# A change to a kernel

A Trainium2 kernel in raw Bass. Each change is traced through the code before it is run; then its result is given, and at the end why.

## The inputs

From the reference program:

~~~python
kernel_name = 'mk_conv_preact_d4_conv_nchw128_r4_27c86f'
~~~

The reference program's inputs, by name, type and shape:

~~~text
x: float32 [2, 32, 64, 64]
L0_conv_mean_table: float32 [16, 16, 32]
L0_conv_std_table: float32 [16, 16, 32]
L0_conv_weight: float32 [1, 32, 1, 1]
L0_conv_bias: float32 [1, 32, 1, 1]
L1_conv_gn_weight: float32 [32]
L1_conv_gn_bias: float32 [32]
L1_conv_w1: float32 [64, 32]
L1_conv_b1: float32 [64]
L1_conv_w2: float32 [32, 64]
L1_conv_b2: float32 [32]
L2_conv_ln_w: float32 [32]
L2_conv_ln_b: float32 [32]
L2_conv_W_in: float32 [128, 32]
L2_conv_conv_w: float32 [64, 4]
L2_conv_conv_b: float32 [64]
L2_conv_W_xproj: float32 [34, 64]
L2_conv_W_dt: float32 [64, 2]
L2_conv_b_dt: float32 [64]
L2_conv_A_log: float32 [64, 16]
L2_conv_D: float32 [64]
L2_conv_W_out: float32 [32, 64]
L3_conv_weight: float32 [32, 288]
L3_conv_offset_w: float32 [18, 32, 3, 3]
L3_conv_mask_w: float32 [9, 32, 3, 3]
~~~

## The kernel

This version passes the check below. Parts that the changes do not touch are left out, as marked.

~~~python
import concourse.bass as bass
import numpy as np
from concourse import mybir
from contextlib import ExitStack
F32 = mybir.dt.float32
BF16 = mybir.dt.bfloat16
U32 = mybir.dt.uint32
ALU = mybir.AluOpType
ACT = mybir.ActivationFunctionType
AX = mybir.AxisListType
P = 128
B, C, H, W = 2, 32, 64, 64
L = H * W
HALF = L // 2
BANK = 512
WP = W + 2
DI = 64
DS = 16
PAIRS = DS // 2
CHUNK = 1024
NCHUNK = L // CHUNK
TAPS = 9
SLOTS = 5
GROUPS = L // P
QUARTER = L // 4
GN_EPS = 1e-5
ROUND = 12582912.0
(M_IDENT, M_OWN, M_PRE, M_PAIR, M_CENTER, M_MEAN, M_LAP, M_DOWN, M_UPR, M_UP, M_UP0, M_PICKB) = range(12)
# ... lines 29 to 35 left out
W_ONE = 0
W_TWO = W_ONE + 2 * 128
# ... lines 38 to 40 left out
W_BC = W_INZ + 128
W_DTA = W_BC + 96
W_DTB = W_DTA + 64
W_OUT = W_DTB + 128
W_SUM = W_OUT + 32
W_OFF = W_SUM + 128
W_L3 = W_OFF + 3 * 32
NW = W_L3 + 4 * 32
class Chain:
    def __init__(self, sem):
        self.sem, self.n, self.loop = sem, 0, 0
    def __call__(self, engine, ins):
        ins.then_inc(self.sem, 1)
        self.n += 1
        engine.wait_ge(self.sem, self.loop + self.n)
# ... lines 56 to 60 left out
def build(nc, x, mats, vecs, wts, bic, anchors, base, sel, out):
    ctx = ExitStack()
    with ctx:
# ... lines 64 to 70 left out
        wt = sb("wt", [P, NW])
        PS = ctx.enter_context(nc.psum_tensor("PS", [P, 8, BANK], F32))
        def M(k, rows=slice(0, P), cols=slice(0, P)):
            return mat[rows, k, cols]
# ... lines 75 to 78 left out
        vchain = Chain(sem("dve_own"))
        def banks(first, n, rows=slice(0, P)):
            return PS[rows, first:first + n, :].rearrange("p b n -> p (b n)")
        def tell(engine, ins, signal, n=1):
            ins.then_inc(signal, 1)
            engine.wait_ge(signal, n)
# ... lines 85 to 93 left out
        def gn_bank_stats(v, q, rows=slice(0, P)):
            vchain(v, nc.vector.bn_stats(st6[rows, q, :], X[rows, q * BANK:(q + 1) * BANK]))
        def gn_partition_stats(v, rows=slice(0, P), banks_done=False):
# ... lines 97 to 103 left out
        def variance(v, n, eps, rows=slice(0, P)):
# ... lines 105 to 108 left out
        with ExitStack() as stage:
            bicubic = stage.enter_context(nc.sbuf_tensor("bicubic", [P, HALF], F32))
            patch = stage.enter_context(nc.sbuf_tensor("patch", [64, 2, 32], F32))
            LMS = stage.enter_context(nc.sbuf_tensor("LMS", [P, 2, P], F32))
            D = stage.enter_context(nc.sbuf_tensor("D", [P, 2, 3], F32))
# ... lines 114 to 121 left out
            with nc.Block() as block:
                @block.sync
                def _(sp):
                    for b in range(B):
                        for h in range(2):
                            q = 2 * b + h
                            sp.dma_start(X[32 * q:32 * q + 32, :], x_half[b, h]).then_inc(x_in, 16)
                    sp.dma_start(bicubic[0:64, :], bic).then_inc(bic_in, 16)
                    sp.dma_start(wt[:, :], wts).then_inc(rest_in, 16)
                    sp.wait_ge(rest_in, 16)
# ... lines 132 to 147 left out
                def _(pe):
# ... lines 149 to 151 left out
                    nc.tensor.matmul(PS[:, 0, 2:4], M(M_PRE), S2[:, :], start=True, stop=True).then_inc(totals0, 1)
                    pe.wait_ge(d_ready, 1)
                    for s in range(2):
                        last = nc.tensor.transpose(PS[0:3, 1, s * P:s * P + P], D[:, s, :], ident)
                    last.then_inc(dt_done, 1)
# ... lines 157 to 159 left out
                    for n in range(4):
                        for s in range(2):
                            last = nc.tensor.matmul(PS[:, 4 * s + n, :], LMS[:, s, :], bicubic[:, n * BANK:(n + 1) * BANK],
                                                    start=True, stop=True)
                        last.then_inc(maps_done, 1)
                @block.vector
                def _(v):
# ... lines 167 to 188 left out
                    nc.vector.tensor_tensor(D[:, 0, 2:3], D[:, 0, 2:3], mrs[:, 0:1], ALU.add).then_inc(d_ready, 1)
# ... lines 190 to 192 left out
                    for n in range(4):
                        cols = slice(n * BANK, (n + 1) * BANK)
# ... lines 195 to 199 left out
        with ExitStack() as stage:
# ... lines 201 to 218 left out
            VD = tile("VD", [P, 3, WP])
# ... lines 220 to 236 left out
            BELOW = ((1, WP, -1), (1, W + 1, 0), (0, W + 1, 1))
            def below_product(engine, j):
                lo, hi, dx = BELOW[j]
# ... lines 240 to 247 left out
            with nc.Block() as block:
# ... lines 249 to 273 left out
                def _(v):
# ... lines 275 to 285 left out
                    nc.vector.scalar_tensor_tensor(gn2[:, 1:2], gn2[:, 0:1], gn2[:, 0:1], gn2[:, 2:3],
                                                   ALU.mult, ALU.add).then_inc(S["gn_stats"], 1)
# ... lines 288 to 310 left out
                    for n, j in enumerate((1, 0, 2)):
                        lo, hi, dx = BELOW[j]
# ... lines 313 to 336 left out
                    for dx in (-1, 0, 1):
                        lo, hi = 1 + dx, W + 1 + dx
# ... lines 339 to 343 left out
                    for dx in (-1, 0, 1):
                        lo, hi = 1 + dx, W + 1 + dx
# ... lines 346 to 348 left out
                    for k in range(TAPS):
                        last = nc.vector.memset(rank[:, k, :], float(TAPS - 1 - k))
# ... lines 351 to 366 left out
                    for n, (neighbours, slots) in enumerate(SUMS):
                        if 0 in slots and n:
                            v.wait_ge(S["prod_free"], 1)
                        for k, slot in zip(neighbours, slots):
                            last = weighted(nc.vector, k, slot)
                        if len(slots) > 1:
                            vchain(v, last)
                            last = pair_sum(nc.vector, *slots)
                        last.then_inc(S["prod_ready"], 1)
# ... lines 376 to 379 left out
                    for n in range(4):
                        cols = slice(n * BANK, (n + 1) * BANK)
# ... lines 382 to 389 left out
                def _(act):
# ... lines 391 to 398 left out
                    for j, dst in enumerate((GD, GU)):
                        act.wait_ge(S["shift_done"], j + 1)
# ... lines 401 to 411 left out
                def _(pe):
                    pe.wait_ge(S["stats1"], 1)
                    nc.tensor.matmul(PS[:, 0, 0:2], M(M_OWN), S2[:, :], start=True, stop=True).then_inc(S["totals1"], 1)
                    pe.wait_ge(S["gn_stats"], 1)
                    nc.tensor.matmul(PS[:, 7, 0:2], M(M_PAIR), gn2[:, 0:2], start=True, stop=True).then_inc(S["gn_totals"], 1)
                    pe.wait_ge(S["gr_ready"], 1)
                    flat = GR[:, :, :].rearrange("p x c -> p (x c)")
                    def shift_rows(k):
                        for n in range(5):
                            hi = min((n + 1) * BANK, WP * C)
                            last = nc.tensor.matmul(PS[:, n, 0:hi - n * BANK], M(k), flat[:, n * BANK:hi], start=True, stop=True)
                        last.then_inc(S["shift_done"], 1)
                    shift_rows(M_DOWN)
                    pe.wait_ge(S["lap_in"], 1)
                    nc.tensor.matmul(PS[:, 6, 0:W], M(M_LAP), avg[:, 1:W + 1], start=True, stop=True).then_inc(S["lap_done"], 1)
# ... lines 427 to 429 left out
                    for dx in (-1, 0, 1):
                        o = PS[:, 5, (1 + dx) * W:(2 + dx) * W]
                        nc.tensor.matmul(o, M(M_UP), VD[:, 1 - dx, 1 + dx:1 + dx + W], start=True, stop=False)
                        last = nc.tensor.matmul(o, M(M_UP0), VD[:, 1 + dx, 1:W + 1], start=False, stop=True)
                    last.then_inc(S["dm_done"], 1)
# ... lines 435 to 438 left out
                    nc.tensor.matmul(PS[:, 6, WP:2 * WP], M(M_DOWN), rn[:, 1, :], start=True, stop=True).then_inc(S["rn_shift_done"], 1)
                    pe.wait_ge(S["mmT_ready"], 1)
                    nc.tensor.transpose(PS[0:2, 7, 0:2], mmT[:, :], M(M_IDENT, slice(0, 2), slice(0, 2))).then_inc(S["mmB_done"], 1)
                    pe.wait_ge(S["mmB_ready"], 1)
                    nc.tensor.matmul(PS[:, 7, 0:2], M(M_PICKB, slice(0, B)), mmB[:, :], start=True, stop=True).then_inc(S["rng_done"], 1)
# ... lines 444 to 446 left out
                    for t, slot in enumerate(order):
# ... lines 448 to 451 left out
                        for n in range(4):
                            last = nc.tensor.matmul(PS[:, n, :], ident,
                                                    prod[:, slot, 0:W, :].rearrange("p x c -> p (x c)")[:, n * BANK:(n + 1) * BANK],
                                                    start=(t == 0), stop=(t == len(order) - 1))
                        last.then_inc(S["prod_free"] if t < len(order) - 1 else S["agg_done"], 1)
                    def ffn_out(m):
                        n, r = m // 2, m % 2
                        pe.wait_ge(S["h_ready"], m + 1)
                        last = nc.tensor.matmul(PS[64 * r:64 * r + 64, n, :], wt[:, W_TWO:W_TWO + 64],
                                                hid[:, r, n * BANK:(n + 1) * BANK], start=True, stop=True)
                        if r == 1:
                            last.then_inc(S["f_psum"], 1)
# ... lines 464 to 475 left out
        UZ = sb("UZ", [P, 2 * L])
        u = UZ[:, 0:L]
        zy = UZ[:, L:2 * L]
# ... lines 479 to 486 left out
        def load_tokens(engine, b, h, shifts):
            q = 2 * b + h
            for j in shifts:
                first = h * HALF + 3 - j
                n = min(HALF, L - first)
                engine.dma_start(XN[32 * j:32 * j + 32, b, first:first + n], g[32 * q:32 * q + 32, 0:n]).then_inc(xn_in[b][h], 16)
        with ExitStack() as stage:
            sq = stage.enter_context(nc.sbuf_tensor("ln_sq", [P, HALF], F32))
# ... lines 495 to 498 left out
            with nc.Block() as block:
                @block.sync
                def _(sp):
                    sp.dma_start(selw[:, :], sel).then_inc(S["sel_in"], 16)
                    sp.wait_ge(S["zeroed"], 1)
                    sp.wait_ge(S["xn_ready"], 4)
                    load_tokens(sp, 0, 0, (0, 1))
                @block.tensor
                def _(pe):
                    nc.tensor.matmul(PS[0:DI, 4, 0:P], wt[0:2, W_DTA:W_DTA + DI], wt[0:2, W_DTB:W_DTB + P],
                                     start=True, stop=True).then_inc(S["dt_psum"], 1)
                    pe.wait_ge(S["stats"], 1)
                    nc.tensor.matmul(PS[:, 0, 0:2], M(M_OWN), S2[:, :], start=True, stop=True).then_inc(S["totals"], 1)
                    pe.wait_ge(S["g_ready"], 1)
# ... lines 513 to 521 left out
                def _(act):
                    nc.scalar.activation(negA[:, :], V(V_A, PAIRS), ACT.Exp).then_inc(S["expA_done"], 1)
                    act.wait_ge(S["sqrt_go"], 1)
                    nc.scalar.activation(std[:, 0:1], std[:, 0:1], ACT.Sqrt).then_inc(S["sqrt_done"], 1)
                    part = lambda n: sq[:, n * BANK:(n + 1) * BANK]
                    for n in range(4):
                        act.wait_ge(S["centered"], n + 1)
                        nc.scalar.activation(part(n), PS[:, n, :], ACT.Square).then_inc(S["squared"], 1)
                    for n in range(4):
                        act.wait_ge(S["var_done"], n + 1)
                        nc.scalar.activation(part(n), PS[:, 4 + n, :], ACT.Ln, bias=V(V_EPS)).then_inc(S["std_done"], 1)
                    for n in range(4):
                        act.wait_ge(S["std_done"], n + 1)
                        nc.scalar.activation(part(n), part(n), ACT.Exp, scale=-0.5).then_inc(S["rstd_done"], 1)
                    act.wait_ge(S["zeroed"], 1)
# ... lines 537 to 539 left out
                def _(v):
                    gn_partition_stats(v, banks_done=True).then_inc(S["stats"], 1)
                    v.wait_ge(S["totals"], 1)
                    vchain(v, nc.vector.tensor_copy(tot[:, 0:2], PS[:, 0, 0:2]))
                    variance(v, 1, GN_EPS).then_inc(S["sqrt_go"], 1)
                    v.wait_ge(S["sqrt_done"], 1)
                    vchain(v, nc.vector.reciprocal(rstd[:, 0:1], std[:, 0:1]))
                    vchain(v, nc.vector.scalar_tensor_tensor(nmrs[:, :], tot[:, 0:1], -1.0, rstd[:, 0:1], ALU.mult, ALU.mult))
                    tell(v, nc.vector.tensor_scalar(g[:, :], X[:, :], rstd[:, 0:1], nmrs[:, :], ALU.mult, ALU.add), S["g_ready"])
# ... lines 549 to 559 left out
                    for n in range(4):
                        cols = slice(n * BANK, (n + 1) * BANK)
                        v.wait_ge(S["rstd_done"], n + 1)
                        vchain(v, nc.vector.tensor_tensor(g[:, cols], PS[:, n, :], sq[:, cols], ALU.mult))
                        tell(v, nc.vector.tensor_scalar(g[:, cols], g[:, cols], V(V_LNW), V(V_LNB), ALU.mult, ALU.add), S["xn_ready"], n + 1)
# ... lines 565 to 574 left out
        parts = sb("parts", [96, L], BF16)
        prime = sb("prime", [P, 16])
        carry = sb("carry", [P, PAIRS])
        pr = {n: sem("proj_" + n) for n in ("xc_psum", "z_psum", "u_done", "z_done", "dt_psum", "v_ready", "bc_psum",
                                            "hi_done", "r_read", "clamp_done", "exp_done", "log_done", "mid_done", "parts_ready", "delta_ready")}
        sc = {n: sem("scan_" + n) for n in ("b_psum", "c_psum", "b_used", "exp_done", "h_done", "hc_done", "y_done", "y_used",
# ... lines 581 to 587 stand in the diff
        GLEN = (H + 2) * W
        G3s = [sb("G3", [96, GLEN])[:, :], UZ[0:96, 0:GLEN]]
        tabs = [t.rearrange("p (x k c) -> p x k c", k=4, c=C)
                for t in (chunk_buffer(0, 8), XN[:, :, :].rearrange("p b n -> p (b n)"))]
        temps = [XN[:, 0, :], scratch]
        tables = [nc.dram_tensor(f"corner_table_{b}", (L, 4 * C), F32, kind="Internal").ap() for b in range(B)]
        idx_all = sb("idx_all", [P, (B * GROUPS + SLOTS) * TAPS], U32)
        idx_slot = sb("idx_slot", [P, SLOTS, TAPS], U32)
        coef = sb("coef", [P, B * GROUPS, TAPS, 4])
        got = sb("got", [P, SLOTS, TAPS, 4, C])
# ... lines 598 to 602 left out
        prodg = sb("prodg", [P, TAPS, 4, C])
# ... lines 604 to 612 left out
        def group_weigh(v, G, slot, uses):
# ... lines 614 to 628 left out
            nc.vector.tensor_tensor(colg[:, 3 * P:3 * P + 3 * C].rearrange("p (t c) -> p t c", c=C),
                                    prodg[:, 6:9, 0, :], prodg[:, 6:9, 1, :], ALU.add).then_inc(l3["sum_done"], 1)
        def group_transpose(pe, G):
            pe.wait_ge(l3["sum_done"], G + 1)
            pe.wait_ge(l3["t_read"], G + 1)
            for r in range(4):
                last = nc.tensor.transpose(PS[:, 6, r * P:r * P + P], colg[:, r * P:r * P + P], ident)
            last.then_inc(l3["t_psum"], 1)
        def group_copy(act, G):
            act.wait_ge(l3["t_psum"], G + 2)
            act.wait_ge(l3["o_psum"], G + 1)
# ... lines 640 to 642 left out
        def group_multiply(pe, b, G, g):
# ... lines 644 to 648 left out
            nc.tensor.matmul(PS[0:C, 7, 0:P], M(M_IDENT, slice(0, 96), slice(0, C)), group_pixels(G3s[b], g),
                             start=False, stop=True).then_inc(l3["o_psum"], 1)
        def group_out(act, b, G, g):
            act.wait_ge(l3["o_psum"], G + 2)
# ... lines 653 to 666 left out
        def scalar_turn(act, G):
            if G >= 2:
                b = (G - 2) // GROUPS
                group_out(act, b, G - 2, G - 2 - b * GROUPS)
            if 1 <= G < B * GROUPS + 1:
# ... lines 672 to 675 left out
        def vector_turn(v, G):
            if G < B * GROUPS:
                group_weigh(v, G, G % SLOTS, G // SLOTS)
        def nothing(k):
            pass
        def project_delta(v, b, c):
            cols = bass.ds(c * CHUNK, CHUNK)
            v.wait_ge(pr["v_ready"], c + (4 * b + 1))
            v.wait_ge(pr["log_done"], c + (4 * b + 1))
# ... lines 685 to 691 stand in the diff
                if n % 4 == 0:
                    pe.wait_ge(xn_in[b][n // 4], 16 * 4)
                if n >= 2:
                    pe.wait_ge(pr["z_done"], 8 * b + n - 1)
                nc.tensor.matmul(PS[:, n % 2, :], wx[:, :], XN[:, b, cols], start=True, stop=True).then_inc(pr["xc_psum"], 1)
                nc.tensor.matmul(PS[:, 2 + n % 2, :], wt[:, W_INZ:W_INZ + P], XN[:, b, cols],
                                 start=True, stop=True).then_inc(pr["z_psum"], 1)
            def delta(c):
# ... lines 700 to 702 left out
                for n in range(2):
                    last = nc.tensor.matmul(PS[:, 4 + n, :], wdt[:, :], u[:, (2 * c + n) * BANK:(2 * c + n + 1) * BANK],
                                            start=True, stop=True)
                last.then_inc(pr["dt_psum"], 1)
            def b_and_c(c):
# ... lines 708 to 711 left out
                for n in range(2):
                    last = nc.tensor.matmul(PS[0:96, 2 * (c % 2) + n, :], wt[:, W_BC:W_BC + 96],
                                            u[:, (2 * c + n) * BANK:(2 * c + n + 1) * BANK], start=True, stop=True)
                last.then_inc(pr["bc_psum"], 1)
# ... lines 716 to 727 left out
        def project_scalar(act, b, between=nothing):
            def gated(n):
                k = 8 * b + n
                cols = slice(n * BANK, (n + 1) * BANK)
                act.wait_ge(pr["xc_psum"], k + 1)
                nc.scalar.activation(u[:, cols], PS[:, n % 2, :], ACT.Silu, bias=V(V_CB)).then_inc(pr["u_done"], 1)
                act.wait_ge(pr["z_psum"], k + 1)
                nc.scalar.activation(zy[:, cols], PS[:, 2 + n % 2, :], ACT.Silu).then_inc(pr["z_done"], 1)
# ... lines 736 to 742 left out
            def exp(c):
                act.wait_ge(pr["clamp_done"], 4 * b + c + 1)
                cols = slice(c * CHUNK, (c + 1) * CHUNK)
                nc.scalar.activation(log_tmps[b][:, cols], log_tmps[b][:, cols], ACT.Exp).then_inc(pr["exp_done"], 1)
            def log(c):
                act.wait_ge(pr["exp_done"], 4 * b + c + 1)
                cols = slice(c * CHUNK, (c + 1) * CHUNK)
                nc.scalar.activation(log_tmps[b][:, cols], log_tmps[b][:, cols], ACT.Ln, bias=1.0).then_inc(pr["log_done"], 1)
            for n in range(4):
                gated(n)
            between(0)
# ... lines 754 to 756 left out
            between(1)
            middle(0), high(2), exp(3), middle(1), log(0)
            between(2)
            high(3), middle(2), log(1), log(2), middle(3), log(3)
            between(3)
        def project_vector(v, b, between=nothing):
            def preactivation(c):
# ... lines 764 to 770 stand in the diff
                v.wait_ge(pr["hi_done"], 4 * b + c + 1)
                if c >= 2:
                    v.wait_ge(pr["mid_done"], 4 * b + c - 1)
                    v.wait_ge(pr["parts_ready"], 4 * b + c - 1)
                nc.vector.tensor_tensor(resid(c)[0:DI, :], banks(2 * (c % 2), 2, slice(0, DI)),
                                        parts[0:DI, c * CHUNK:(c + 1) * CHUNK], ALU.subtract).then_inc(pr["r_read"], 1)
            def low(c):
                rows = parts[0:32, c * CHUNK:(c + 1) * CHUNK]
                v.wait_ge(pr["mid_done"], 4 * b + c + 1)
                nc.vector.tensor_tensor(rows, resid(c)[0:32, :], rows, ALU.subtract).then_inc(pr["parts_ready"], 1)
            preactivation(0)
            between(0)
            preactivation(1), preactivation(2), left(0), preactivation(3), left(1)
            between(1)
            low(0), left(2), low(1)
            between(2)
# ... lines 787 to 796 left out
        def broadcast(pe, i, j, which, first, waited):
# ... lines 798 to 800 left out
            for n in range(2):
                last = nc.tensor.matmul(PS[:, first + n, :], selb[:, which, j, :],
                                        parts[:, bass.ds(i * CHUNK + n * BANK, BANK)], start=True, stop=True)
            last.then_inc(sc["c_psum" if which else "b_psum"], 1)
        def start_y(pe, i, c):
            pe.wait_ge(sc["y_used"], c + 1)
# ... lines 807 to 809 left out
        def add_states(pe, c, j):
            pe.wait_ge(sc["hc_done"], c * PAIRS + (j + 2))
            for n in range(2):
                last = nc.tensor.matmul(PS[:, 4 + n, :], wt[:, W_SUM:W_SUM + P], dBC[:, j % 2, n * BANK:(n + 1) * BANK],
                                        start=False, stop=(j == PAIRS - 1))
            last.then_inc(sc["y_done"], 1)
        def scan_tensor(pe, i, c, between=nothing, ends=False):
# ... lines 817 to 828 left out
        def scan_scalar(act, i, c, between=nothing):
# ... lines 830 to 837 left out
        def gate(v, tok, c):
            v.wait_ge(sc["y_done"], c * PAIRS + (PAIRS + 2))
            nc.vector.tensor_tensor(zy[:, tok], banks(4, 2), zy[:, tok], ALU.mult).then_inc(sc["y_used"], 1)
        def scan_vector(v, i, c, between=nothing):
            tok = bass.ds(i * CHUNK, CHUNK)
            vchain(v, nc.vector.tensor_tensor(du, dl[:, tok], u[:, tok], ALU.mult))
            for j in range(PAIRS):
                s = c * PAIRS + j
                v.wait_ge(sc["b_psum"], s + 1)
                tell(v, nc.vector.tensor_tensor(banks(0, 2), du, banks(0, 2), ALU.mult), sc["b_used"], s + 2)
                v.wait_ge(sc["exp_done"], s + 1)
                v.wait_ge(sc["hc_done"], s + 1)
                tell(v, nc.vector.tensor_tensor_scan(hs, dA[:, j % 2, :], banks(0, 2), carry[:, j:j + 1], ALU.mult, ALU.add),
# ... lines 851 to 854 left out
                nc.vector.tensor_tensor(dBC[:, j % 2, :], hs, banks(2, 2), ALU.mult).then_inc(sc["hc_done"], 1)
                if j in TURN_AFTER:
                    between(TURN_AFTER.index(j))
            gate(v, tok, c)
        LAST = NCHUNK * PAIRS
        def helped_tensor(pe, c):
            for j in range(PAIRS):
                s = c * PAIRS + j
                if s + 1 < LAST:
                    broadcast(pe, c, j + 1, 1, 2, (sc["hc_done"], s + 2))
                if j == 0:
                    start_y(pe, c, c)
# ... lines 867 to 872 stand in the diff
            nc.scalar.activation(Bs[s % 2], banks(0, 2), ACT.Copy).then_inc(sc["b_used"], 1)
        def helped_scalar(act, c):
            act.wait_ge(pr["delta_ready"], c + 1)
            for j in range(PAIRS):
                s = c * PAIRS + j
                act.wait_ge(sc["h_done"], s + 2)
                nc.scalar.activation(banks(6, 2), dl[:, c * CHUNK:(c + 1) * CHUNK], ACT.Exp,
                                     scale=negA[:, j:j + 1]).then_inc(sc["exp_done"], 1)
                if s + 2 < LAST:
                    copy_b(act, s + 2)
        def helped_gpsimd(pool, c):
            pool.wait_ge(sc["du_done"], c + 1)
            for j in range(PAIRS):
                s = c * PAIRS + j
                pool.wait_ge(sc["b_used"], s + 2)
                pool.wait_ge(sc["h_done"], s + 1)
                nc.gpsimd.tensor_tensor(dBu[j % 2], dus[c % 2], Bs[j % 2], ALU.mult).then_inc(sc["dbu_done"], 1)
        def helped_du(v, c):
            v.wait_ge(pr["delta_ready"], c + 1)
            if c >= 2:
                v.wait_ge(sc["dbu_done"], (c - 1) * PAIRS + 2)
            nc.vector.tensor_tensor(dus[c % 2], dl[:, c * CHUNK:(c + 1) * CHUNK], u[:, c * CHUNK:(c + 1) * CHUNK],
                                    ALU.mult).then_inc(sc["du_done"], 1)
        def helped_vector(v, c):
            for j in range(PAIRS):
                s = c * PAIRS + j
                v.wait_ge(sc["dbu_done"], s + 3)
                v.wait_ge(sc["exp_done"], s + 1)
                v.wait_ge(sc["hc_done"], s + 1)
                tell(v, nc.vector.tensor_tensor_scan(hs, banks(6, 2), dBu[j % 2], carry[:, j:j + 1], ALU.mult, ALU.add),
                     sc["h_done"], s + 3)
                nc.vector.tensor_copy(carry[:, j:j + 1], hs[:, CHUNK - 1:CHUNK])
                if j == 0 and c:
                    gate(v, slice((c - 1) * CHUNK, c * CHUNK), c - 1)
                v.wait_ge(sc["c_psum"], s + 1)
                v.wait_ge(sc["y_done"], s + 1)
                nc.vector.tensor_tensor(dBC[:, j % 2, :], hs, banks(2, 2), ALU.mult).then_inc(sc["hc_done"], 1)
                if j == 2 and c + 1 < NCHUNK:
                    project_delta(v, 0, c + 1)
# ... lines 912 to 939 stand in the diff
            g4 = temp(0, HALF)
            bases, yx, corner0 = (temp(HALF + 2 * n * k, 2 * n).rearrange("p (g k) -> p g k", k=2 * TAPS) for k in range(3))
            msk = temp(HALF + 6 * n, n).rearrange("p (g k) -> p g k", k=TAPS)
# ... lines 943 to 972 stand in the diff
                for n in range(2):
                    for q in range(4):
                        for dy in range(3):
# ... lines 976 to 987 stand in the diff
                                         ACT.Copy).then_inc(l3["below_in"], 1)
                between(0)
                between(1)
                act.wait_ge(l3["mask_in"], b + 1)
                nc.scalar.activation(msk, msk, ACT.Exp, scale=-1.0).then_inc(l3["mask_exp"], 1)
                between(2)
            def vector(v, between=nothing):
                vchain(v, nc.vector.memset(G3[:, 0:W], 0.0))
                tell(v, nc.vector.memset(G3[:, GLEN - W:GLEN], 0.0), l3["zeroed"], b + 1)
                gn_partition_stats(v, rows, banks_done=True).then_inc(l3["stats"], 1)
                v.wait_ge(l3["totals"], b + 1)
                vchain(v, nc.vector.tensor_copy(tot[rows, 0:2], PS[rows, 0, 0:2]))
                variance(v, 1, GN_EPS, rows).then_inc(l3["sqrt_go"], 1)
                v.wait_ge(l3["sqrt_done"], b + 1)
                vchain(v, nc.vector.reciprocal(rstd[rows, 0:1], std[rows, 0:1]))
# ... lines 1003 to 1033 stand in the diff
                vchain(v, nc.vector.scalar_tensor_tensor(flat, flat, -1.0, flat, ALU.mult, ALU.min))
                vchain(v, nc.vector.tensor_scalar(flat, flat, 1.0, 0.0, ALU.add, ALU.max))
                v.wait_ge(l3["mask_exp"], b + 1)
                vchain(v, nc.vector.tensor_scalar(msk, msk, 1.0, None, ALU.add))
                vchain(v, nc.vector.reciprocal(msk, msk))
                for r in range(2):
                    vchain(v, nc.vector.tensor_tensor(cm[:, r, :, :], hat[:, r, :, 0::2], msk, ALU.mult))
                    for s in range(2):
                        vchain(v, nc.vector.tensor_tensor(coef[:, gs, :, 2 * r + s], cm[:, r, :, :], hat[:, s, :, 1::2], ALU.mult))
                between(2)
# ... lines 1044 to 1048 left out
        IN_PREPARE = IN_SCAN + NCHUNK * TURNS
        REST = GROUPS + 2
        assert TURNS == SLOTS and (B * GROUPS - REST) % SLOTS == 0
        EARLY = 28
        with nc.Block() as block:
            @block.sync
            def _(sp):
                load_tokens(sp, 0, 1, range(4))
                for h in range(2):
                    load_tokens(sp, 1, h, range(4))
                for b in range(B):
                    prep[b][0](sp)
                for b in range(B):
                    for first, last in ((0, EARLY), (EARLY, GROUPS)):
                        sp.wait_ge(l3["o_read"], GROUPS * b + last + 1)
                        to, source = (t.rearrange("c (q n) -> c q n", q=4)[:, :, 32 * first:32 * last]
                                      for t in (out[b].rearrange("c y x -> c (y x)"), G3s[b][0:C, 0:L]))
                        sp.dma_start(to, source).then_inc(l3["out_dma"], 16)
                sp.wait_ge(l3["out_dma"], 16 * 2 * B)
            @block.gpsimd
            def _(pool):
                for c in range(NCHUNK):
# ... lines 1071 to 1078 stand in the diff
                    with nc.gpsimd.Fori(0, turns) as i:
                        for k in range(SLOTS):
                            slot = (first + k) % SLOTS
                            group_gather(pool, b, i * SLOTS + (first + SLOTS + k), slot, idx_slot[:, slot, :])
                    for G in range(first + SLOTS * (turns + 1), first + GROUPS):
                        group_gather(pool, b, G, G % SLOTS, idx_slot[:, G % SLOTS, :])
            @block.tensor
            def _(pe):
# ... lines 1087 to 1090 left out
                broadcast(pe, 0, 1, 0, 0, (sc["b_used"], 2))
                broadcast(pe, 0, 0, 1, 2, None)
                broadcast(pe, 0, 2, 0, 0, (sc["b_used"], 3))
                for c in range(NCHUNK):
# ... lines 1095 to 1115 left out
            def _(act):
# ... lines 1117 to 1130 left out
                with nc.scalar.Fori(0, (B * GROUPS - REST) // SLOTS) as i:
                    for k in range(SLOTS):
                        scalar_turn_in_loop(act, 1, i * SLOTS + (REST + k), i * SLOTS + (REST - GROUPS + k))
                scalar_turn(act, B * GROUPS)
                scalar_turn(act, B * GROUPS + 1)
            @block.vector
            def _(v):
                nc.vector.memset(idx_all[:, GROUPS * TAPS:], 0)
                nc.vector.memset(colg[:, :], 0.0)
                for k, (signal, n) in enumerate((
                        (sc["h_done"], 2), (sc["hc_done"], 1), (sc["y_done"], 2), (sc["y_used"], 1), (sc["b_used"], 1),
                        (sc["dbu_done"], 2),
                        (l3["prod_done"], SLOTS), (l3["t_psum"], 1), (l3["t_read"], 1), (l3["o_psum"], 1), (l3["o_read"], 1))):
                    nc.vector.memset(prime[:, k:k + 1], 0.0).then_inc(signal, n)
                vchain(v, nc.vector.memset(carry[:, :], 0.0))
                project_vector(v, 0)
# ... lines 1147 to 1153 stand in the diff
                v.wait_ge(pr["delta_ready"], 8)
                v.wait_ge(pr["parts_ready"], 8)
                with nc.vector.Fori(0, NCHUNK) as i:
                    vchain.enter(i, 1)
                    def turn(k):
                        G = i * TURNS + (IN_SCAN + k)
# ... lines 1160 to 1166 stand in the diff
                with nc.vector.Fori(0, (B * GROUPS - REST) // SLOTS) as i:
                    for k in range(SLOTS):
                        G = i * SLOTS + (REST + k)
                        group_weigh(v, G, (REST + k) % SLOTS, i + (REST + k) // SLOTS)
def _square_constants():
    m = np.zeros((NMAT, P, P), np.float32)
    i = np.arange(P)
    m[M_IDENT] = np.eye(P)
    same_channel = i[:, None] % C == i[None, :] % C
    m[M_OWN] = 0.5 * (same_channel & (i[:, None] // 64 == i[None, :] // 64))
    m[M_PRE] = 0.5 * (same_channel & (i[:, None] // 64 == 1))
    same_quadrant = i[:, None] // C == i[None, :] // C
    m[M_PAIR] = 0.5 * (same_quadrant & (i[:, None] // 2 == i[None, :] // 2))
    m[M_MEAN] = same_quadrant / C
    m[M_CENTER] = m[M_IDENT] - m[M_MEAN]
    for b in range(B):
        for y in range(H):
# ... lines 1184 to 1209 left out
def _bicubic_rows():
# ... lines 1211 to 1214 left out
    rows = np.zeros((64, HALF), np.float32)
    for h in range(2):
        part = k[:, h * HALF:(h + 1) * HALF]
        rows[h] = part[replaced]
        rows[32 + 16 * h:48 + 16 * h] = part
        rows[32 + 16 * h + replaced] = 0.0
    rows[2] = 1.0
# ... lines 1222 to 1232 left out
    for part in range(3):
# ... lines 1234 to 1238 left out
def kernel(**inputs):
# ... lines 1240 to 1256 left out
    for q in range(4):
        r = q % 2
        first = W_ONE + 128 * (q // 2) + 64 * r
# ... lines 1260 to 1268 left out
    for part in range(3):
# ... lines 1270 to 1279 left out
    l3 = a["L3_conv_weight"].reshape(C, C, TAPS).transpose(2, 1, 0)
# ... lines 1281 to 1295 left out
~~~

## The check

Each version is built for the chip and then run in the instruction-level simulator with its race detector on. The run must end, and the outputs must be finite and agree with the reference within bounds. A version can fail by a data race, a semaphore race, a deadlock, NaN or inf, wrong values, a read of memory that it has not written, or a refusal by the build. The simulator fills memory that was never written with NaN and refuses most reads of bytes that still belong to an earlier tile. The race detector takes semaphore waits and drains, with what follows from them, as order. Queue order serves between TensorE's matmuls and transposes, except in the row-tile case below; on another engine it does not order a compute instruction's write after an earlier compute instruction's read, whatever the distance. It also counts as data races, when nothing orders them, two engines on one PSUM bank and 32-partition quadrant, reads included; two matmuls from different row tiles of one tiling mode into one bank and quadrant; and two Pool instructions in which different Q7 cores both read or both write the same 16 partitions, the cores being counted from each operand's start partition. A wait on an engine's compute instruction covers its earlier compute instructions. Most reads of SBUF or PSUM bytes last written under another tensor's name are refused, padding included.

## Change 1, to the kernel above

~~~diff
--- before.py
+++ after.py
@@ -581,7 +581,7 @@
                                             "dbu_done", "du_done",
                                             "o_psum")}
         l3 = {n: sem("l3_" + n) for n in (
-            "stats", "totals", "sqrt_go", "sqrt_done", "g_ready", "corner_ready", "shift_done", "below_in", "below_ready", "table_in",
+            "stats", "totals", "sqrt_go", "sqrt_done", "g_ready", "corner_ready", "right_ready", "shift_done", "below_in", "below_ready", "table_in",
             "zeroed", "g3_in", "g3_ready", "off_psum", "mask_in", "mask_exp", "base_in", "resid_in",
             "idx_ready", "prod_done", "rows_done", "sum_done", "t_psum", "t_read", "o_psum", "o_read", "out_dma")}
         gathered = [sem(f"gathered{k}") for k in range(SLOTS)]
@@ -685,7 +685,8 @@
             nc.vector.tensor_tensor(dl[:, cols], dl[:, cols], log_tmps[b][:, cols], ALU.add).then_inc(pr["delta_ready"], 1)
         def project_tensor(pe, b, between=nothing):
             if b == 1:
-                pe.wait_ge(l3["below_ready"], 1)
+                pe.wait_ge(l3["below_in"], 4)
+                pe.wait_ge(l3["below_ready"], 4)
                 pe.wait_ge(l3["mask_in"], 1)
             def tokens(n):
                 cols = slice(n * BANK, (n + 1) * BANK)
@@ -764,7 +765,7 @@
                 cols = slice(c * CHUNK, (c + 1) * CHUNK)
                 v.wait_ge(pr["dt_psum"], 4 * b + c + 1)
                 if b == 1 and c == 0:
-                    v.wait_ge(l3["table_in"], 16)
+                    v.wait_ge(l3["table_in"], 32)
                 nc.vector.tensor_scalar(log_tmps[b][:, cols], banks(4, 2), V(V_BDT), 20.0, ALU.add, ALU.min).then_inc(pr["clamp_done"], 1)
                 nc.vector.tensor_scalar(dl[:, cols], banks(4, 2), bdt20[:, :], 0.0, ALU.add, ALU.max).then_inc(pr["v_ready"], 1)
             def left(c):
@@ -867,6 +868,8 @@
                 add_states(pe, c, j)
                 if s + 3 < LAST:
                     broadcast(pe, c, j + 3, 0, 0, (sc["b_used"], s + 4))
+                if c == NCHUNK - 1 and j in (5, 6):
+                    output_first(pe, j - 5)
         def copy_b(act, s):
             act.wait_ge(sc["dbu_done"], s + 1)
             act.wait_ge(sc["b_psum"], s + 1)
@@ -912,28 +915,37 @@
                 if j == 4 and c + 1 < NCHUNK:
                     helped_du(v, c + 1)
             if c == NCHUNK - 1:
+                output_vector(v, 0, (0, 1))
                 gate(v, slice(c * CHUNK, (c + 1) * CHUNK), c)
+        def output_half(pe, b, h, n):
+            q = 2 * b + h
+            last = nc.tensor.matmul(PS[32 * q:32 * q + 32, n, :], wt[:, W_OUT:W_OUT + C],
+                                    zy[:, h * HALF + n * BANK:h * HALF + (n + 1) * BANK], start=True, stop=True)
+            if h == 1:
+                last.then_inc(sc["o_psum"], 1)
+        def output_first(pe, n):
+            pe.wait_ge(sc["b_used"], LAST + 1)
+            pe.wait_ge(sc["y_used"], NCHUNK)
+            for h in range(2):
+                output_half(pe, 0, h, n)
         def output_tensor(pe, b):
-            for h, n in ((0, 0), (0, 1), (0, 2), (0, 3), (1, 0), (1, 1), (1, 2), (1, 3)):
-                if (h, n) == (0, 0):
-                    pe.wait_ge(sc["hc_done"], NCHUNK * PAIRS * (b + 1) + 1)
-                if (h, n) == (1, 2):
+            pe.wait_ge(sc["hc_done"], LAST * (b + 1) + 1)
+            for n in range(2 - 2 * b, 4):
+                output_half(pe, b, 0, n)
+            for n in range(2 - 2 * b, 4):
+                if n == 2:
                     pe.wait_ge(sc["y_used"], NCHUNK * (b + 1) + 1)
-                q = 2 * b + h
-                last = nc.tensor.matmul(PS[32 * q:32 * q + 32, n, :], wt[:, W_OUT:W_OUT + C],
-                                        zy[:, h * HALF + n * BANK:h * HALF + (n + 1) * BANK], start=True, stop=True)
-                if h == 1:
-                    last.then_inc(sc["o_psum"], 1)
-        def output_vector(v, b):
+                output_half(pe, b, 1, n)
+        def output_vector(v, b, banks_of):
             rows = slice(64 * b, 64 * b + 64)
-            for n in range(4):
+            for n in banks_of:
                 cols = slice(n * BANK, (n + 1) * BANK)
                 v.wait_ge(sc["o_psum"], 4 * b + n + 1)
                 vchain(v, nc.vector.tensor_tensor(X[rows, cols], X[rows, cols], PS[rows, n, :], ALU.add))
                 gn_bank_stats(v, n, rows)
         def prepare(b):
             rows = slice(64 * b, 64 * b + 64)
-            n = GROUPS * TAPS
+            n = n_idx = GROUPS * TAPS
             G3, tab = G3s[b], tabs[b]
             def temp(first, count):
                 return temps[b][:, first:first + count]
@@ -943,30 +955,33 @@
             om = scratch[:, 8 * CHUNK:9 * CHUNK].rearrange("p (g k) -> p g k", k=32)
             hat = temp(0, 4 * n).rearrange("p (r g k) -> p r g k", r=2, k=2 * TAPS)
             cm = temp(4 * n, 2 * n).rearrange("p (r g k) -> p r g k", r=2, k=TAPS)
+            def load_image(engine, h):
+                for j in range(3):
+                    first = W + h * HALF - (j - 1)
+                    engine.dma_start(G3[32 * j:32 * j + 32, first:first + HALF],
+                                     g4[64 * b + 32 * h:64 * b + 32 * h + 32, :]).then_inc(l3["g3_in"], 16)
             def sync(sp):
                 sp.wait_ge(l3["zeroed"], b + 1)
                 sp.dma_start(bases.rearrange("p g k -> p (g k)"), base).then_inc(l3["base_in"], 16)
                 sp.wait_ge(l3["g_ready"], b + 1)
-                for h in range(2):
-                    for j in range(3):
-                        first = W + h * HALF - (j - 1)
-                        sp.dma_start(G3[32 * j:32 * j + 32, first:first + HALF],
-                                     g4[64 * b + 32 * h:64 * b + 32 * h + 32, :]).then_inc(l3["g3_in"], 16)
-                sp.wait_ge(l3["corner_ready"], b + 1)
-                sp.wait_ge(l3["below_ready"], b + 1)
-                sp.dma_start(tables[b].rearrange("(y x) n -> y (x n)", y=H),
-                             tab[rows, :, :, :].rearrange("p x k c -> p (x k c)")).then_inc(l3["table_in"], 16)
-                sp.wait_ge(l3["off_psum"], b + 1)
+                load_image(sp, 0)
+                for k, (first, last) in enumerate(((0, W // 2 - 1), (W // 2 - 1, W))):
+                    sp.wait_ge(l3["right_ready"], 2 * b + k + 1)
+                    sp.wait_ge(l3["below_in"], 4 * b + 2 * k + 2)
+                    sp.wait_ge(l3["below_ready"], 4 * b + 2 * k + 2)
+                    sp.dma_start(tables[b].rearrange("(y x) n -> y x n", y=H)[:, first:last, :].rearrange("y x n -> y (x n)"),
+                                 tab[rows, first:last, :, :].rearrange("p x k c -> p (x k c)")).then_inc(l3["table_in"], 16)
+                sp.wait_ge(l3["off_psum"], 2 * b + 2)
                 for h in range(2):
                     q = 2 * b + h
                     sp.dma_start(G3[0:C, h * HALF:(h + 1) * HALF], X[32 * q:32 * q + 32, :]).then_inc(l3["resid_in"], 16)
-                sp.wait_ge(l3["table_in"], 16 * (b + 1))
+                sp.wait_ge(l3["table_in"], 32 * (b + 1))
             def tensor(pe, between=nothing):
                 pe.wait_ge(l3["stats"], b + 1)
                 nc.tensor.matmul(PS[rows, 0, 0:2], M(M_OWN, rows, rows), S2[rows, :], start=True, stop=True).then_inc(l3["totals"], 1)
-                pe.wait_ge(l3["corner_ready"], b + 1)
                 for n in range(4):
-                    nc.tensor.matmul(PS[rows, n, :], M(M_DOWN, cols=rows), tab[:, 16 * n:16 * n + 16, 0, :],
+                    pe.wait_ge(l3["corner_ready"], 4 * b + n + 1)
+                    nc.tensor.matmul(PS[rows, n, :], M(M_DOWN, rows, rows), tab[rows, 16 * n:16 * n + 16, 0, :],
                                      start=True, stop=True).then_inc(l3["shift_done"], 1)
                 between(0)
                 pe.wait_ge(l3["g3_ready"], b + 1)
@@ -976,12 +991,15 @@
                             first = q * QUARTER + n * BANK + dy * W
                             last = nc.tensor.matmul(PS[32 * q:32 * q + 32, 4 + n, :], wt[0:96, W_OFF + 32 * dy:W_OFF + 32 * dy + 32],
                                                     G3[:, first:first + BANK], start=(dy == 0), stop=(dy == 2))
-                last.then_inc(l3["off_psum"], 1)
+                    last.then_inc(l3["off_psum"], 1)
                 between(1)
                 between(2)
             def scalar(act, between=nothing):
                 act.wait_ge(l3["sqrt_go"], b + 1)
                 nc.scalar.activation(std[rows, 0:1], std[rows, 0:1], ACT.Sqrt).then_inc(l3["sqrt_done"], 1)
+                act.wait_ge(l3["zeroed"], b + 1)
+                act.wait_ge(l3["g_ready"], b + 1)
+                load_image(act, 1)
                 for n in range(4):
                     act.wait_ge(l3["shift_done"], 4 * b + n + 1)
                     nc.scalar.activation(tab[rows, 16 * n:16 * n + 16, 2, :], PS[rows, n, :].rearrange("p (x c) -> p x c", c=C),
@@ -1003,31 +1021,48 @@
                 vchain(v, nc.vector.scalar_tensor_tensor(nmrs[rows, :], tot[rows, 0:1], -1.0, rstd[rows, 0:1], ALU.mult, ALU.mult))
                 tell(v, nc.vector.tensor_scalar(g4[rows, :], X[rows, :], rstd[rows, 0:1], nmrs[rows, :], ALU.mult, ALU.add),
                      l3["g_ready"], b + 1)
-                vchain(v, nc.vector.memset(tab[rows, W - 1, 1::2, :], 0.0))
-                vchain(v, nc.vector.memset(tab[64 - 64 * b:P - 64 * b, :, 0, :], 0.0))
-                vchain(v, nc.vector.transpose(tab[rows, :, 0, :], g4[rows, :].rearrange("p (y x) -> p x y", x=W)))
-                tell(v, nc.vector.tensor_copy(tab[rows, 0:W - 1, 1, :], tab[rows, 1:W, 0, :]), l3["corner_ready"], b + 1)
-                between(0)
+                for n in range(4):
+                    xs = slice(16 * n, 16 * n + 16)
+                    nc.vector.transpose(tab[rows, xs, 0, :], g4[rows, :].rearrange("p (y x) -> p x y", x=W)[:, xs, :]
+                                        ).then_inc(l3["corner_ready"], 1)
+                nc.vector.memset(tab[rows, W - 1, 1::2, :], 0.0)
+                v.wait_ge(l3["corner_ready"], 4 * b + 2)
+                nc.vector.tensor_copy(tab[rows, 0:W // 2 - 1, 1, :], tab[rows, 1:W // 2, 0, :]).then_inc(l3["right_ready"], 1)
+                v.wait_ge(l3["corner_ready"], 4 * b + 4)
+                nc.vector.tensor_copy(tab[rows, W // 2 - 1:W - 1, 1, :], tab[rows, W // 2:W, 0, :]).then_inc(l3["right_ready"], 1)
+                for n in range(4):
+                    lo, hi = max(16 * n, 1), 16 * n + 16
+                    v.wait_ge(l3["shift_done"], 4 * b + n + 1)
+                    nc.vector.tensor_copy(tab[rows, lo - 1:hi - 1, 3, :],
+                                          PS[rows, n, (lo - 16 * n) * C:].rearrange("p (x c) -> p x c", c=C)
+                                          ).then_inc(l3["below_ready"], 1)
                 cols = G3.rearrange("p (y x) -> p y x", x=W)
                 v.wait_ge(l3["g3_in"], 96 * (b + 1))
                 vchain(v, nc.vector.memset(cols[0:32, :, 0], 0.0))
                 tell(v, nc.vector.memset(cols[64:96, :, W - 1], 0.0), l3["g3_ready"], b + 1)
-                v.wait_ge(l3["below_in"], 4 * b + 4)
-                nc.vector.tensor_copy(tab[rows, 0:W - 1, 3, :], tab[rows, 1:W, 2, :]).then_inc(l3["below_ready"], 1)
+                between(0)
                 v.wait_ge(l3["base_in"], 16 * (b + 1))
-                v.wait_ge(l3["off_psum"], b + 1)
-                vchain(v, nc.vector.transpose(om.rearrange("p g k -> p (g k)"), banks(4, 2)))
-                vchain(v, nc.vector.tensor_tensor(yx, om[:, :, 0:18], bases, ALU.add))
+                gs = slice(b * GROUPS, (b + 1) * GROUPS)
+                def positions(half):
+                    part = slice(16 * half, 16 * half + 16)
+                    v.wait_ge(l3["off_psum"], 2 * b + half + 1)
+                    vchain(v, nc.vector.transpose(om[:, part, :].rearrange("p g k -> p (g k)"), PS[:, 4 + half, :]))
+                    vchain(v, nc.vector.tensor_tensor(yx[:, part, :], om[:, part, 0:18], bases[:, part, :], ALU.add))
+                def corners(half):
+                    part = slice(16 * half, 16 * half + 16)
+                    vchain(v, nc.vector.tensor_scalar(corner0[:, part, :], yx[:, part, :], 0.5, 0.0, ALU.subtract, ALU.max))
+                    vchain(v, nc.vector.tensor_scalar(corner0[:, part, :], corner0[:, part, :], float(H - 2), ROUND, ALU.min, ALU.add))
+                    vchain(v, nc.vector.tensor_scalar(corner0[:, part, :], corner0[:, part, :], ROUND, None, ALU.subtract))
+                    vchain(v, nc.vector.scalar_tensor_tensor(
+                        idx_all[:, b * n_idx:(b + 1) * n_idx].rearrange("p (g k) -> p g k", k=TAPS)[:, part, :],
+                        corner0[:, part, 0::2], float(W), corner0[:, part, 1::2], ALU.mult, ALU.add))
+                    nc.vector.memset(prime[:, 12 + 2 * b + half:13 + 2 * b + half], 0.0).then_inc(l3["idx_ready"], 1)
+                positions(0)
+                corners(0)
+                positions(1)
                 tell(v, nc.vector.tensor_copy(msk, om[:, :, 18:27]), l3["mask_in"], b + 1)
                 between(1)
-                vchain(v, nc.vector.tensor_scalar(corner0, yx, 0.5, 0.0, ALU.subtract, ALU.max))
-                vchain(v, nc.vector.tensor_scalar(corner0, corner0, float(H - 2), ROUND, ALU.min, ALU.add))
-                vchain(v, nc.vector.tensor_scalar(corner0, corner0, ROUND, None, ALU.subtract))
-                gs = slice(b * GROUPS, (b + 1) * GROUPS)
-                vchain(v, nc.vector.scalar_tensor_tensor(
-                    idx_all[:, b * n:(b + 1) * n].rearrange("p (g k) -> p g k", k=TAPS),
-                    corner0[:, :, 0::2], float(W), corner0[:, :, 1::2], ALU.mult, ALU.add))
-                nc.vector.memset(prime[:, 12 + b:13 + b], 0.0).then_inc(l3["idx_ready"], 1)
+                corners(1)
                 vchain(v, nc.vector.tensor_tensor(hat[:, 0, :, :], yx, corner0, ALU.subtract))
                 vchain(v, nc.vector.tensor_scalar(hat[:, 1, :, :], hat[:, 0, :, :], 1.0, None, ALU.subtract))
                 flat = hat.rearrange("p r g k -> p (r g k)")
@@ -1071,8 +1106,8 @@
                     helped_gpsimd(pool, c)
                 for b in range(B):
                     first = b * GROUPS
-                    pool.wait_ge(l3["table_in"], 16 * (b + 1))
-                    pool.wait_ge(l3["idx_ready"], b + 1)
+                    pool.wait_ge(l3["table_in"], 32 * (b + 1))
+                    pool.wait_ge(l3["idx_ready"], 2 * b + 1)
                     for G in range(first, first + SLOTS):
                         group_gather(pool, b, G, G % SLOTS, idx_all[:, G * TAPS:(G + 1) * TAPS])
                     turns = GROUPS // SLOTS - 1
@@ -1147,7 +1182,7 @@
                 v.wait_ge(pr["parts_ready"], 4)
                 for c in range(NCHUNK):
                     helped_vector(v, c)
-                output_vector(v, 0)
+                output_vector(v, 0, (2, 3))
                 prep[0][3](v)
                 project_vector(v, 1, lambda k: vector_turn(v, k))
                 vchain(v, nc.vector.memset(carry[:, :], 0.0))
@@ -1160,7 +1195,7 @@
                         group_weigh(v, G, (IN_SCAN + k) % SLOTS, i + (IN_SCAN + k) // SLOTS)
                     scan_vector(v, i, i + NCHUNK, turn)
                 vchain.leave(NCHUNK)
-                output_vector(v, 1)
+                output_vector(v, 1, range(4))
                 prep[1][3](v, lambda k: vector_turn(v, IN_PREPARE + k))
                 for G in range(IN_PREPARE + 3, REST):
                     vector_turn(v, G)
~~~

### Trace

1. Hunks in order.
- a. New semaphore `l3["right_ready"]`.
- b. `project_tensor` b=1 waits `below_in` 4 and `below_ready` 4.
- c. `preactivation` waits `table_in` 32.
- d. `helped_tensor` calls `output_first` at c=3, j=5,6 (banks 0,1, partitions 0-63).
- e. `output_vector(v, 0, (0, 1))` moves before the last `gate`; the output matmuls are split; `n_idx` is added.
- f. `load_image` is split over SP and ACT; the table DMA goes in two halves; `off_psum` 2b+2; `table_in` 32(b+1).
- g. Shift matmuls wait `corner_ready` per n and use `M(M_DOWN, rows, rows)`.
- h. `off_psum` increments per n.
- i. ACT issues `load_image(act, 1)`.
- j. DVE: four transposes, two copies into `tab` k=1, four copies from PSUM banks 0-3 into k=3, `positions`/`corners` by halves.
- k. Pool waits `table_in` 32(b+1), `idx_ready` 2b+1.
- l, m. `output_vector` arguments.

2. Counts in `output_first`. LAST = 32. `b_used` is primed 1 and `copy_b` for s=0..31 adds 32, so `LAST + 1` = 33 comes after `copy_b(31)`. ACT issues that at s=29 (`s + 2 < LAST`). It needs `h_done` 31 (scan s=28: 28+3), `dbu_done` 32 (prime 2 plus the product of s=29) and `b_psum` 32 (broadcast j+3=7, issued at j=4). All lie before j=5 on PE, so the wait is reachable and banks 0,1 are free. `y_used` 4 = prime plus gates 0..2; gate 2 is issued at c=3, j=0. Columns read: h=0, n=0,1 gives zy 0..1023; h=1 gives 2048..3071, chunks 0 and 2, both gated.

3. Can the moved `output_vector` block? DVE waits `o_psum` 1 and 2 after j=7; PE issues both at j=5,6 without needing later DVE work. Then `gate` waits `y_done` 34 after `add_states` j=7. `output_tensor` b=0 runs n=2,3: `hc_done` 33 frees banks 2,3; h=0 reads zy 1024..2047; h=1 waits `y_used` 5 and reads 3072..4095. `o_psum` reaches 3, 4. For b=1, n=0..3 gives 5..8, matching `4 * b + n + 1`. DVE's reads of banks 0,1 touch other banks than PE's writes of 2,3. No cycle.

4. Shift matmuls. Transpose n increments `corner_ready` to 4b+n+1; matmul n waits that and writes `PS[rows, n, :]`, 16×32 = 512 columns. The latest earlier readers of banks 0-3 are DVE instructions ahead of the transposes, covered by the wait. The contraction now covers only `rows`, so the dropped memset of the other half's k=0 is no longer needed for reads. Whether `M_DOWN` is block diagonal is in lines left out. With K=64 the tiles for one b share one row tile and use separate banks.

5. Two readers of bank n. ACT: `act.wait_ge(l3["shift_done"], 4 * b + n + 1)`, then an `activation` Copy from `PS[rows, n, :]` into `tab[..., 2, :]`, incrementing `below_in`. DVE, new: `v.wait_ge(l3["shift_done"], 4 * b + n + 1)`, then `tensor_copy(tab[rows, lo - 1:hi - 1, 3, :], PS[rows, n, (lo - 16 * n) * C:]...)`, incrementing `below_ready`. For b=0, n=0: ACT reads bank 0, partitions 0-63, columns 0..511; DVE reads bank 0, partitions 0-63, columns 32..511 (lo=1). For n=1..3 both read the whole bank. Quadrants 0 and 1 coincide.

6. Does anything order them? The hunk removes `v.wait_ge(l3["below_in"], 4 * b + 4)`, and the old k=3 copy read SBUF. DVE's waits in `vector` before its copy n are its own (`zeroed`, `g_ready`, `corner_ready` and those of `vchain`), `totals` (PE), `sqrt_done` (ACT's Sqrt, earlier than ACT's copies) and `shift_done` (PE). PE waited only `stats` and `corner_ready` before those matmuls. None follows from ACT's copy n. ACT's waits before its copy are `sqrt_go`, `zeroed`, `g_ready` (all DVE instructions before the transposes) and `shift_done`; none follows from DVE's copy n. The waits on `below_in` and `below_ready` sit on SP and PE, after both. The Trainium skill, "PSUM — Partial Sum Buffer", states that ScalarE and VectorE on one bank and quadrant collide even when both only read. The check counts the same pair as a data race. The pair is unordered on every schedule, first in `prep[0]` at bank 0.

7. `tab` memset. `nc.vector.memset(tab[rows, W - 1, 1::2, :], 0.0)` has no increment; SP's second table DMA covers x=31..63 after `right_ready` 2b+2, a later DVE instruction, which covers it. The k=1 copies write x 0..30 and 31..62; the k=3 copies write x 0..14, 15..30, 31..46, 47..62. Neither touches x=63.

8. Table halves. First half x 0..30 needs k=0 (transposes 0,1, behind `right_ready` 1), k=1, k=2 (`below_in` 2: x 0..31), k=3 (`below_ready` 2: x 0..30). All present. The two DMAs give 32 per b; the waits are at 32, 64, full totals.

9. `g3_in`. SP and ACT each issue three DMAs, 96 per b, and the only wait is `96 * (b + 1)`, the full total. ACT waits `zeroed` and `g_ready` like SP. Destination rows overlap between halves in neither column range: first..first+2047 and first+2048 onward.

10. `off_psum` by halves. `positions(0)` reads bank 4 after 2b+1 while PE writes bank 5, a different bank. `om` halves are 16×32 = 512 columns. SP's residual DMA into `G3` waits 2b+2, after all reads. The shadowed `n` in `vector` is bypassed by `n_idx`; `temp` slices use the outer 288. `prime` columns 12..15 fit in 16. `hat` overwrites `g4` after the `g3_in` wait.

11. Pool and the second half of indices. Pool waits `idx_ready` 2b+1, so groups 0..15 of b; the first five gathers read `idx_all` groups 0..4, inside half 0. Later gathers use `idx_slot`, whose filling is in lines left out.

12. `project_tensor` b=1 overwrites banks 0-3 after `below_in` 4 and `below_ready` 4, covering both readers, and `XN` reads are unchanged.

13. Weighing. Steps 2-4 and 7-12 close or rest on omitted lines. Steps 5-6 show a certain fault: ACT and DVE read banks 0-3, quadrants 0-1, ordered only after the same matmul and not against each other. No earlier deadlock or refusal shows in the printed lines. The forecast is a data race by PSUM bank conflict in `prep[0]`.

Verdict before the run: it fails with a data race (chance of passing: 4 in 100).

### Result

The version failed with a data race.

~~~text
PsumBankConflict: PSUM bank conflict (core 0): Activation READ(PS) and the earlier DVE READ(PS) both use PSUM bank 0, partitions 0-31, and nothing orders them: the earlier instruction is DVE instruction #351 and engine Activation is only synchronized with DVE instructions through #344.
Prior Instruction I-3928 : DVE TensorCopy wait:S[l3_shift_done]>=1 out=[dt.float32@scratch_set+96:[[9216, 64], [128, 15], [1, 32]]] in=[dt.float32@PS_set+32:[[4096, 64], [1, 480]]]  update:S[l3_below_ready]++1
Current Instruction I-3107 : ACT Activation wait:S[l3_shift_done]>=1 out=[dt.float32@scratch_set+64:[[9216, 64], [128, 16], [1, 32]]] in=[dt.float32@PS_set:[[4096, 64], [1, 512]], 0, 1, 0] func=ActivationFunctionType.Copy  update:S[l3_below_in]++1
~~~

## Trying a fix

Steps 5 and 6 found this: DVE #351 is the new `tensor_copy` for b=0, n=0, and the ACT Copy of bank 0, partitions 0-31, is ordered only after DVE #344. A wait on `below_in` supplies the missing order for every n and b.

~~~diff
--- before.py
+++ after.py
@@ -1033,5 +1033,5 @@
                 for n in range(4):
                     lo, hi = max(16 * n, 1), 16 * n + 16
-                    v.wait_ge(l3["shift_done"], 4 * b + n + 1)
+                    v.wait_ge(l3["below_in"], 4 * b + n + 1)
                     nc.vector.tensor_copy(tab[rows, lo - 1:hi - 1, 3, :],
                                           PS[rows, n, (lo - 16 * n) * C:].rearrange("p (x c) -> p x c", c=C)
~~~

ACT's copy n waits `shift_done` 4b+n+1 and then raises `below_in` to 4b+n+1, so DVE follows both the matmul and ACT's read in each bank. ACT's copies need only PE and earlier DVE work, so no cycle shows. Later ACT reads use other banks. What remains is the block form of `M_DOWN` and the filling of `idx_slot`, both in left-out lines, plus any fault behind this first one. Chance of passing: 85 in 100.

The patched version passed the check.

The run confirms that waiting for `below_in` 4b+n+1 orders both reads of each bank, and that no further fault stops the simulated run; the patched version was not run on a chip. The patch cures the fault. It gives up the overlap of ACT's and DVE's copies from the same bank; DVE's copy n may still run beside ACT's copy n+1. One sentence of the try is too wide: ACT reads banks 0-3 again in `gated` for b=1. Those reads are ordered after DVE's copies of `prep[0]`, because PE waits `below_ready` 4 before the matmuls that `xc_psum` and `z_psum` count.

## Why change 1 failed

The deciding rule is in the check and in the Trainium skill, "PSUM — Partial Sum Buffer": two engines may not use one bank and quadrant at once, reads included. The ACT copy also stands in the original kernel. There DVE waited `below_in` 4b+4 and read k=2 from SBUF, so that copy had no PSUM read to set against ACT's.

By the same page, overlapping reads on a chip raise `PSUM_COLLISION`, status 1004, and mostly return wrong data; not run.

The trace in hindsight. Steps 5 and 6 decided it and hold: they named both readers and the removed `below_in` wait. Step 2's total of 33 for `b_used` assumed `copy_b` for s=0 and 1 in left-out lines. Step 4 (`M_DOWN` block diagonal) and step 11 (filling of `idx_slot`) also rested on left-out lines and said so. The patched version keeps all three unchanged and passes, which settles them in the simulator only. The trace named no second fault, and the run showed none.

To carry over. When a copy is changed to read PSUM instead of an SBUF copy, list every other engine that reads or writes that bank and quadrant, and find what orders each against the copy. A shared wait on the producing matmul does not order the readers against each other.
